# A change to a kernel

A Trainium2 kernel in raw Bass. Each change is traced through the code before it is run; then its result is given, and at the end why.

## The inputs

The reference program's inputs, by name, type and shape:

~~~text
L0_attn_x: float32 [4, 1024, 256]
L0_attn_Wc_down: float32 [256, 128]
L0_attn_Wq_up: float32 [128, 256]
L0_attn_Wkv_up: float32 [128, 32]
L0_attn_Wc_proj: float32 [256, 256]
L0_ffn_centroids: float32 [8, 256]
L0_ffn_ln_g: float32 [8, 256]
L0_ffn_ln_b: float32 [8, 256]
L0_ffn_W1: float32 [8, 256, 1024]
L0_ffn_b1: float32 [8, 1024]
L0_ffn_W2: float32 [8, 1024, 256]
L0_ffn_b2: float32 [8, 256]
~~~

## The kernel

This version passes the check below. Parts that the changes do not touch are left out, as marked.

~~~python
from contextlib import ExitStack
import concourse.bass as bass
import concourse.mybir as mybir
F32 = mybir.dt.float32
BF16 = mybir.dt.bfloat16
I32 = mybir.dt.int32
U32 = mybir.dt.uint32
ALU = mybir.AluOpType
ACT = mybir.ActivationFunctionType
AX = mybir.AxisListType.X
ds = bass.ds
P = 128
B, T, D = 4, 1024, 256
NTOK = B * T
NT = NTOK // P
TB = T // P
NH, HD = 16, 16
LAT = D // 2
GH = 4
NG = NH // GH
NQ = 512
QC = T // NQ
DC = D // P
EPS = 1e-5
SCALE = 1.0 / HD ** 0.5
LOWEST = -3.0e38
E, F = 8, 1024
FC = F // P
NPAR = 2 * DC + FC
NS = NT + E - 1
QPART = (0, 0, 0, 1, 1, 2)
KPART = (0, 1, 2, 0, 1, 0)
NR = len(QPART) * HD
KR = NR + 3
NB = B * NG
LATE = E - 2
QT = 4
RX = 4
OBT = 8
STEPS = [(c, j, max(0, j - c * (NQ // P)) * P) for c in range(QC) for j in range((c + 1) * (NQ // P))]
DIAG = [s for s, (c, j, off) in enumerate(STEPS) if j >= c * (NQ // P)]
LAST = len(STEPS) - 1
C0 = NQ // P - 1
PER = [max(1, NQ // (NQ - off) // 2 * 2) if NQ - off <= NQ // 2 else 1 for _, _, off in STEPS]
UNITS = [[tuple(range(h, h + per)) for h in range(0, GH, per)] for per in PER]
UNIT_AT = [sum(len(u) for u in UNITS[:s]) for s in range(len(STEPS) + 1)]
NU = UNIT_AT[-1]
RB = 4
RING = 4
STB = 3
SUMS = {0: (10,), 1: (11,), 3: (0,), 4: (1, 2), 5: (3,), 7: (4,), 8: (5,), 9: (6,), 10: (7,), 11: (8, 9)}
def unit_of(bank, s):
    w = NQ - STEPS[s][2]
    return bank[:, 0:PER[s] * w].rearrange("p (h q) -> p h q", h=PER[s])
BW = NQ // P
MS = GH * BW
def max_units(c):
    rows = [(h, i) for h in range(GH) for i in range(c * BW, (c + 1) * BW)]
    whole = [(h, i, k, NQ, (k + 1) * BW == i + 1) for h, i in rows for k in range((i + 1) // BW)]
    rests = [(h, i, (i + 1) // BW, (i + 1) % BW * P, True) for h, i in rows if (i + 1) % BW]
    pairs = []
    while rests:
        one = rests.pop(0)
        mate = next(k for k, two in enumerate(rests) if two[3] == NQ - one[3])
        pairs.append([one, rests.pop(mate)])
    return [[m] for m in whole] + pairs
SETS = [max_units(c) for c in range(QC)]
MAXES = SETS[0] + SETS[1]
NM = len(MAXES)
SET_FIRST = [0, len(SETS[0])]
SET_LAST = [len(SETS[0]) - 1, NM - 1]
M_STEPS = 4
FIRST = ("q00", "k", "q01", "q10", "q11")
FIRST_AT = {2: ("q00",), 3: ("k", "q01"), 4: ("q10", "q11")}
PIECES = {"q00": (0, 2), "q01": (0, 6), "k": (1, 3), "q10": (2, 2), "q11": (2, 6)}
ORDER = list(PIECES)
VALUES_AT = (1, 8)
KEYS_AT = (1, 9)
def piece_no(b, name):
    return (b - 1) * len(ORDER) + ORDER.index(name)
def rows_of(name):
    return 2 * QC * HD if name == "k" else P
LEAD = 38
EARLY = 22
MLAT = 5
def schedule():
    cols = [0.0]
    for n in range(NB):
        for s, (_, _, off) in enumerate(STEPS):
            for heads in UNITS[s]:
                cols.append(cols[-1] + len(heads) * (NQ - off) / NQ)
    c0 = cols[UNIT_AT[C0 + 1]]
    def reached(x):
        return EARLY + x * (c0 + LEAD - EARLY) / c0 if x < c0 else x + LEAD
    marks = []
    for r in range(NB):
        for n in range(NM):
            marks.append((NM * r + n, ("max", r, n)))
        for c in range(QC):
            marks.append((NM * r + SET_LAST[c] + MLAT + 0.5, ("m", r, c)))
    marks.append((SET_LAST[0] + 0.3, ("values", 0, None)))
    for b in range(1, B):
        for name, (g, s) in PIECES.items():
            marks.append((reached(cols[NU * (NG * (b - 1) + g) + UNIT_AT[s]]) + 0.2, ("piece", b, name)))
        g, s = VALUES_AT
# ... lines 106 to 108 left out
    at = [sum(v < reached(x) for v, _ in marks) for x in cols]
    return events, at
EVENTS, EVENT_AT = schedule()
FOLD_AT = 6
DONE = []
# ... lines 114 to 118 left out
DONE_AT = [DONE.index(event) + 1 for event in range(len(EVENTS))]
def beyond(t, start):
    return not isinstance(t, int) or t > start
def inside(t, end):
    return not isinstance(t, int) or t < end
def past(eng, sem, n):
    if beyond(n, 0):
        eng.wait_ge(sem, n)
def alone(eng, spare):
    eng.sem_inc(spare, 1)
def build(nc, x, Wc_down, Wq_up, Wkv_up, Wc_proj, centroids, ln_g, ln_b, W1, b1, W2, b2, out):
    nc.disable_value_cache = True
    with ExitStack() as ctx:
        sb = lambda name, shape, dt=F32: ctx.enter_context(nc.sbuf_tensor(name, shape, dt))
        sem = lambda name: ctx.enter_context(nc.semaphore(name))
        x1_rows = nc.dram_tensor("x1_rows", (NTOK, D), F32, kind="Internal").ap()
        W1s = sb("W1s", [P, DC, E * F])
        ident = sb("ident", [P, P])
        identb = sb("identb", [P, P], BF16)
        eps = sb("eps", [P, 1])
        IDX = sb("IDX", [P, NS], I32)
        EX = sb("EX", [P, NS], I32)
# ... lines 141 to 145 left out
        Y = sb("Y", [P, NT * D])
        LT = sb("LT", [P, NTOK])
        LX = sb("LX", [P, NT, E])
# ... lines 149 to 152 left out
        PT = sb("PT", [P, NPAR, E])
# ... lines 154 to 156 left out
        G = thirds[0:E, 0:NPAR * P]
# ... lines 158 to 162 left out
        first_x = [sem(f"first_x{t}") for t in range(8)]
        attention(nc, eps, eps2, spare, xv, Wc_down, Wq_up, Wkv_up, Wc_proj, centroids, ident, identb, Y, W1s, w1_v, w1_in,
                  W2s, w2_v, w2_in, LT, LX, Wpx, xr_in, x1_rows, causal, thirds, lg, G, (ln_g, ln_b, b1),
                  (below, ones, ints, intp), IDX, EX, PT)
        experts(nc, spare, b2, ident, eps, eps2, Y, W1s, w1_in, W2s, w2_in, x1_rows, LT, IDX, EX, PT, first_x, out)
def load_w2(sp, W2s, w2_v, w2_in, e):
    sp.dma_start(W2s[:, e, :].rearrange("p (c d) -> p c d", c=FC), w2_v[e]).then_inc(w2_in, 16)
def gather_first(pool, Y, x1_rows, IDX, first_x, t):
    pool.indirect_dma_start(out=Y[:, t * D:(t + 1) * D], out_offset=None, in_=x1_rows[:, :],
                            in_offset=bass.IndirectOffsetOnAxis(ap=IDX[:, t:t + 1], axis=0),
                            bounds_check=NTOK - 1, oob_is_err=False).then_inc(first_x[t], 16)
def rows_in(LT, k):
    return LT[:, k * QT * D:(k + 1) * QT * D].rearrange("p (i d) -> p i d", d=D)
def attention(nc, eps, eps2, spare, xv, Wc_down, Wq_up, Wkv_up, Wc_proj, centroids, ident, identb, Y, W1s, w1_v, w1_in,
              W2s, w2_v, w2_in, LT, LX, Wpx, xr_in, x1_rows, causal, thirds, lg, G, params, masks, IDX, EX, PT):
    below, ones, ints, intp = masks
    with ExitStack() as ctx:
        sb = lambda name, shape, dt=F32: ctx.enter_context(nc.sbuf_tensor(name, shape, dt))
        sem = lambda name: ctx.enter_context(nc.semaphore(name))
        psum = lambda name, shape, dt=F32: ctx.enter_context(nc.psum_tensor(name, shape, dt))
        Wq = sb("Wq", [P, D])
        WqT = sb("WqT", [P, NG, HD, GH])
        Wkv = sb("Wkv", [P, 2 * HD])
        Q = W2s[:, 0:4, :].rearrange("p e f -> p (e f)").bitcast(BF16)\
            .rearrange("p (g c h q) -> p g c h q", g=NG, c=QC, h=GH)
        room_kv = sb("room_kv", [P, 4 * NQ])
        K = [room_kv[:, k * T // 2:(k + 1) * T // 2].bitcast(BF16) for k in range(2)]
        V = [room_kv[:, T + k * 2 * TB * HD:T + (k + 1) * 2 * TB * HD].rearrange("p (j d u) -> p j d u", j=TB, u=2)
             for k in range(2)]
        T3 = thirds[:, 0:T].bitcast(BF16).rearrange("p (n t) -> p n t", n=2)
        T1, T2 = (W2s[:, E - 1, k * T:(k + 1) * T].bitcast(BF16).rearrange("p (n t) -> p n t", n=2) for k in range(2))
        K1, K2, K3 = (thirds[0:2 * QC * HD, T + k * NQ // 2:T + (k + 1) * NQ // 2].bitcast(BF16) for k in range(3))
        R1 = sb("R1", [P, NQ])
        MP = [sb(f"MP{k}", [P, QC + 1, MS]) for k in range(2)]
        mx = sb("mx", [P, MS])
        mr = sb("mr", [P, 2, MS])
        NMX = [sb(f"NMX{c}", [P, 3, MS], BF16) for c in range(QC)]
        MT = [sb(f"MT{c}", [3 * MS, P], BF16) for c in range(QC)]
# ... lines 201 to 208 left out
        def parts(name):
            if name == "k":
                return [t[:, :] for t in (K1, K2, K3)]
            c = int(name[-1])
            return [t[:, int(name[1]), c * NQ:(c + 1) * NQ] for t in (T1, T2, T3)]
        def weights(name):
            half = 2 * int(name[1])
            return WqT[:, half:half + 2, :, :].rearrange("p g d h -> p (g d h)")
        def piece(pe, b, name, bank):
            if name == "k":
                for c in range(QC):
                    last = pe.matmul(bank[2 * c * HD:2 * (c + 1) * HD, :], Wkv[:, :],
                                     LT[:, b * T + c * NQ:b * T + (c + 1) * NQ], start=True, stop=True)
                return last
            c = int(name[-1])
            return pe.matmul(bank, weights(name), LT[:, b * T + c * NQ:b * T + (c + 1) * NQ], start=True, stop=True)
        def send_keys(sp, b, part):
            for r in range(len(KPART)):
                for c in range(QC):
                    if KPART[r] == part:
                        sp.dma_start(K[b % 2][r * HD:(r + 1) * HD, c * NQ:(c + 1) * NQ],
                                     (K1, K2, K3)[part][2 * c * HD:(2 * c + 1) * HD, :]).then_inc(k_in, 16)
        def send_queries(sp, g, part):
            half, quarter = divmod(g, 2)
            rows = slice(quarter * GH * HD, (quarter + 1) * GH * HD)
            for r in range(len(QPART)):
                for c in range(QC):
                    if QPART[r] == part:
                        sp.dma_start(Q[r * HD:(r + 1) * HD, g, c, :, :].rearrange("d h q -> d (h q)"),
                                     (T1, T2, T3)[part][rows, half, c * NQ:(c + 1) * NQ]).then_inc(q_in[g], 16)
        bank = psum("bank", [P, 8, NQ])
        W = QT * D
        X = Y
        XN = [W1s[:, 0, (2 + k) * F:(3 + k) * F].rearrange("p (i d) -> p i d", i=QT) for k in range(2)]
        XT = [W1s[:, c, e * F:(e + 1) * F].rearrange("p (c t) -> p c t", c=DC) for c, e in ((1, 2), (1, 3), (0, 5))]
        Wd = W1s[:, 0, 4 * F:4 * F + DC * LAT].rearrange("p (c n) -> p c n", c=DC)
        LC = W1s[:, 0, 4 * F + D:4 * F + D + NQ]
        Cn = W1s[0:E, 0, 4 * F + D + NQ:5 * F]
        SD = sb("SD", [P, NT])
        CT = sb("CT", [P, DC, 2 * HD])
# ... lines 249 to 285 left out
        HT = QT - 1
        def x_of(t, i):
            return X[:, t * W + i * D:t * W + (i + 1) * D]
        def normalise(eng, t, i):
            return eng.tensor_scalar(XN[t % 2][:, i, :], x_of(t, i), mv[t % 3][:, i, 0:1], rs[t % 3][:, i:i + 1],
                                     ALU.subtract, ALU.mult)
        def spot(name):
            i = FIRST.index(name)
            return i, room[i % 2][0:rows_of(name), :], left[i][0:rows_of(name), :]
# ... lines 295 to 303 left out
            def made(name, part):
                sp.wait_ge((first1, first2, first3)[part], FIRST.index(name) + 1)
# ... lines 306 to 311 left out
        def norm_gpsimd(pool):
            pool.memset(ident[:, :], 0.0).then_inc(masks_made, 1)
            pool.memset(identb[:, :], 0.0).then_inc(masks_made, 1)
            pool.memset(causal[:, :], 0.0).then_inc(masks_made, 1)
# ... lines 316 to 327 left out
            def third(name):
                i, _, rest = spot(name)
                pool.wait_ge(first2, i + 1)
                pool.tensor_tensor(parts(name)[2], rest, parts(name)[1], ALU.subtract).then_inc(first3, 1)
# ... lines 332 to 348 left out
        def x_logits(dve, b):
            dve.wait_ge(lx_folded, b + 1)
            tiles = slice(b * TB, (b + 1) * TB)
            dve.tensor_tensor(LX[:, tiles, :].rearrange("p (h i) e -> p h i e", h=2),
                              lxp[b][:, 0:TB * E].rearrange("p (i h e) -> p h i e", i=QT, h=2),
                              SD[:, tiles].rearrange("p (h i) -> p h i", h=2).unsqueeze(3)
                              .broadcast_to([P, 2, QT, E]), ALU.mult).then_inc(lx_done, 1)
# ... lines 356 to 358 left out
            def statistics(t, k):
                dve.wait_ge(x_in[t], 16)
                for i in range(QT):
                    last = dve.bn_stats(st[k][:, i, :], x_of(t, i))
                last.then_inc(stats, 1)
                dve.wait_ge(stats, t + 1)
                past(dve, xn_dve, HT * (t - 2))
                past(dve, xn_pool, (QT - HT) * (t - 2))
                for i in range(QT):
                    last = dve.bn_aggr(mv[k][:, i, :], st[k][:, i, :])
                last.then_inc(aggr, 1)
            def inverse(t, k):
                dve.wait_ge(sd_ready, t + 1)
                past(dve, xn_pool, (QT - HT) * (t - 2))
                dve.reciprocal(rs[k][:, :], SD[:, t * QT:(t + 1) * QT]).then_inc(rstd, 1)
            def centre():
                dve.wait_ge(c_in, 16)
                dve.tensor_reduce(cm[0:E, 0:1], Cn, AX, ALU.add).then_inc(c_step, 1)
                dve.wait_ge(c_step, 1)
                dve.tensor_scalar(cm[0:E, 1:2], cm[0:E, 0:1], -1.0 / D, None, ALU.mult).then_inc(c_step, 1)
                dve.wait_ge(c_step, 2)
                dve.tensor_scalar(Cn, Cn, cm[0:E, 1:2], None, ALU.add).then_inc(c_step, 1)
            def remainder(name):
                i, bank, rest = spot(name)
                dve.wait_ge(first1, i + 1)
                dve.tensor_tensor(rest, bank, parts(name)[0], ALU.subtract).then_inc(first_left, 1)
# ... lines 385 to 403 left out
        def down(pe, t):
            pe.wait_ge(xt_copied, t + 1)
            past(pe, lt_copied, t)
            for c in range(DC):
                mm = pe.matmul(ltp, Wd[:, c, :], XT[t % 3][:, c, :], start=c == 0, stop=c == DC - 1)
            mm.then_inc(lt_ready, 1)
        def x_parts(pe, b):
            pe.wait_ge(c_copied, 1)
            if 0 < b < B - 1:
                pe.wait_ge(lx_done, b)
            for h in range(2):
                for c in range(DC):
                    at = 32 * (2 * h + c)
                    mm = pe.matmul(lxp[b][at:at + 32, :], CT[:, c, :], XT[(2 * b + h) % 3][:, c, :], start=True, stop=True)
            mm.then_inc(lx_ready, 1)
        def x_fold(pe, b):
            pe.wait_ge(folds, 3)
            pe.wait_ge(lx_copied, b + 1)
            for i in range(QT):
                mm = pe.matmul(lxp[b][:, 2 * E * i:2 * E * (i + 1)], LC[:, i * P:(i + 1) * P],
                               fold[:, :, :].rearrange("p h e -> p (h e)"), start=True, stop=True)
            mm.then_inc(lx_folded, 1)
        def norm_tensor(pe):
            pe.wait_ge(masks_made, 6)
            for _ in range(3):
                pe.matmul(room[0][:, :], ident[:, :], causal[:, :], start=True, stop=True)
            pe.wait_ge(w_in, 48)
            for t in range(N1):
                for i in range(QT):
# ... lines 433 to 436 left out
                    for c in range(DC):
                        last = pe.transpose(xtp[t % 2][:, c, i * P:(i + 1) * P], XN[t % 2][:, i, c * P:(c + 1) * P],
                                            ident[:, :])
                last.then_inc(xt_ready, 1)
                if t == 1:
                    pe.wait_ge(c_step, 3)
                    for c in range(DC):
                        last = pe.transpose(lxp[0][:, c * E:(c + 1) * E], Cn[:, c * P:(c + 1) * P], ident[0:E, 0:E])
                    last.then_inc(c_turned, 1)
                if t:
# ... lines 447 to 461 left out
            def root(t, k):
                act.wait_ge(aggr, t + 1)
                act.activation(SD[:, t * QT:(t + 1) * QT], mv[k][:, :, 1], ACT.Sqrt, bias=eps[:, :]).then_inc(sd_ready, 1)
            def x_copy(b):
                act.wait_ge(lx_ready, b + 1)
                act.activation(LC, lxp[b], ACT.Copy).then_inc(lx_copied, 1)
            def latent(t, k):
                act.wait_ge(lt_ready, t + 1)
                act.activation(LT[:, t * (QT * P):(t + 1) * (QT * P)], ltp, ACT.Copy).then_inc(lt_copied, 1)
            def second(name):
                i, _, rest = spot(name)
                act.wait_ge(first_left, i + 1)
                act.activation(parts(name)[1], rest, ACT.Copy).then_inc(first2, 1)
# ... lines 475 to 483 left out
                                   ACT.Copy).then_inc(c_copied, 1)
                if t:
                    latent(t - 1, (t - 1) % 2)
                if t > 1 and t % 2 == 0:
                    x_copy(t // 2 - 1)
                for name in FIRST_AT.get(t, ()):
                    i, bank, _ = spot(name)
                    act.wait_ge(first_ready, i + 1)
                    act.activation(parts(name)[0], bank, ACT.Copy).then_inc(first1, 1)
                for name in FIRST_AT.get(t - 1, ()):
                    second(name)
                if t + 2 < N1:
                    root(t + 2, (t + 2) % 3)
            latent(N1 - 1, (N1 - 1) % 2)
            x_copy(B - 1)
        PR = [W2s[:, 4 + k, :].rearrange("p (h q) -> p h q", h=GH) for k in range(RB - 1)]
        late = [W1s[:, c, LATE * F:E * F].rearrange("p (h q) -> p h q", h=GH) for c in range(DC)]
        PR.append(late[0])
        OS, DEN = [late[1][:, c, :] for c in range(QC)], [late[1][:, QC + c, :] for c in range(QC)]
        RC = [sb(f"RC{c}", [P, 2 * GH * NQ // P]) for c in range(QC)]
        den_rows = nc.dram_tensor("den_rows", (QC, 2 * GH, NQ), F32, kind="Internal").ap()
        YT = Y[:, :].rearrange("p (c t) -> p c t", c=DC)
        ST = [bank[:, k, :] for k in range(STB)]
        OB = bank[:, STB, :]
        ring = [bank[:, k, :] for k in (6, 7, 5, 4)]
        ring_ready = sem("ring_ready")
        ring_done = sem("ring_done")
        part1 = sem("part1")
        part2 = sem("part2")
        part3 = sem("part3")
        m_in = [[sem(f"m_in{g}_{c}") for c in range(QC)] for g in range(NG)]
        merged = sem("merged")
        m_step = sem("m_step")
        nmx_ready = sem("nmx_ready")
        st_ready = sem("st_ready")
        exp_done = sem("exp_done")
        masked = sem("masked")
        pv_done = sem("pv_done")
        o_copied = sem("o_copied")
        o_out = [sem(f"o_out{c}") for c in range(QC)]
        inverted = sem("den_inverted")
        den_out = [sem(f"den_out{c}") for c in range(QC)]
        den_in = [sem(f"den_in{c}") for c in range(QC)]
        normed = sem("normed")
        wp_in = sem("wp_in")
        wp_step = sem("wp_step")
        wp_turned = sem("wp_turned")
        NQD = NT // QT
        rows = [rows_in(LT, k) for k in range(RX)]
        YC = Y[:, :].rearrange("p (c t) -> p c t", c=DC)
        square = [R1[:, k * D:(k + 1) * D] for k in range(2)]
        ssq = sb("ssq", [P, NT])
        sd2 = sb("sd2", [P, NT])
        rs2 = sb("rs2", [P, NT])
        nt = [sb(f"nt{k}", [P, NT]) for k in range(3)]
# ... lines 539 to 546 left out
        ROOT = 5
        SOON = 4
# ... lines 549 to 551 left out
        TE = NT + 1
        used = [0]
        def carve(*shape):
            size = 1
            for k in shape:
                size *= k
            at = used[0]
            used[0] += size
            assert used[0] <= 4 * NQ
            flat = room_kv[:, at:at + size]
            if len(shape) == 2:
                return flat.rearrange("p (a b) -> p a b", a=shape[0])
            return flat
        iota = carve(2 * NT)
        first_slot = carve(NT)
# ... lines 567 to 570 left out
        OH = carve(E * TE // 2).bitcast(BF16).rearrange("p (e t) -> p e t", e=E)
# ... lines 572 to 576 left out
        tiles = carve(E)
# ... lines 578 to 585 left out
        exf = carve(NS)
        exc = R1[:, 0:NS * (E - 1)].rearrange("p (s e) -> p s e", e=E - 1)
        NQT = NT // OBT
        counts_q = Y[:, 0:OBT * P // 2].bitcast(BF16).rearrange("p (q t) -> p q t", t=OBT)
        counts_a = Y[:, NQ:NQ + OBT * NS // 2].bitcast(BF16).rearrange("p (a t) -> p a t", t=OBT)
        TQ = Y[:, 2 * NQ:2 * NQ + NT * P // 2].bitcast(BF16).rearrange("p (q t) -> p q t", t=NT)
        TA = Y[:, 6 * NQ:6 * NQ + NT * 3 * NS // 2].bitcast(BF16).rearrange("p (k a t) -> p k a t", k=3, t=NT)
# ... lines 593 to 603 left out
        def over(ap, shape, axis):
            return ap.unsqueeze(axis).broadcast_to(shape)
        def half_of(t):
            first = QT if t % 2 == 0 else 0
            return bank[:, first:first + QT, :]
        def pj(n):
            return half_of(n // QT)[:, n % QT, :]
        def route_sync(sp, store, spread):
            for t in range(NQD):
                k = t % RX
                sp.wait_ge(x1_ready, QT * (t + 1))
                sp.dma_start(x1v[:, t * QT:(t + 1) * QT, :], rows[k]).then_inc(x1_out[k], 16)
                if t == 0:
                    store(NB - 1, 1)
# ... lines 618 to 621 left out
                if 0 < t <= NQD - RX:
                    sp.wait_ge(x1_out[t - 1], 16)
                    sp.dma_start(rows[t - 1], xv[:, (t - 1 + RX) * QT:(t + RX) * QT, :]).then_inc(xr_in[t - 1], 16)
            for e in range(LATE, E):
                sp.dma_start(W1s[:, :, e * F:(e + 1) * F], w1_v[e]).then_inc(w1_in, 16)
# ... lines 627 to 630 left out
        MADE = 15
# ... lines 632 to 669 left out
        def route_scalar(act):
            for t in range(NQD):
                for n in range(QT * t, QT * (t + 1)):
                    act.wait_ge(pj_ready, n + 1)
                    past(act, squared, n - 1)
                    act.activation(square[n % 2], pj(n)[:, 0:D], ACT.Square,
                                   accum_out=ssq[:, n:n + 1]).then_inc(squared, 1)
                act.wait_ge(squared, QT * (t + 1))
                act.activation(sd2[:, t * QT:(t + 1) * QT], ssq[:, t * QT:(t + 1) * QT], ACT.Sqrt, bias=eps[:, :],
                               scale=1.0 / D).then_inc(sd2_ready, 1)
        def route_vector(dve, begin, end):
            def logits(t):
                cols = slice(t * QT, (t + 1) * QT)
                dve.wait_ge(lg_step, 2 * t + 1)
                dve.tensor_tensor(lg[:, cols, :], tl[t % 2][:, :, :], LX[:, cols, :], ALU.add).then_inc(lg_step, 1)
            for t in range(begin, end):
                cols = slice(t * QT, (t + 1) * QT)
                n = ROOT * t
                dve.wait_ge(sd2_ready, t + 1)
# ... lines 689 to 706 left out
                for i in range(QT):
                    row = rows[t % RX][:, i, :]
                    dve.scalar_tensor_tensor(out=row, in0=pj(t * QT + i)[:, 0:D],
                                             scalar=nt[0][:, t * QT + i:t * QT + i + 1], in1=row,
# ... lines 711 to 713 left out
        def sort_tensor(pe):
            pe.wait_ge(par_in, 48)
            pe.wait_ge(x1_ready, NT - QT)
            for k in range(NPAR):
                last = pe.transpose(ptp[:, k * E:(k + 1) * E], G[:, k * P:(k + 1) * P], ident[0:E, 0:E])
            last.then_inc(par_t, 1)
            pe.wait_ge(made, MADE)
# ... lines 721 to 729 left out
        def sort_scalar(act):
            act.wait_ge(par_t, 1)
            act.activation(PT[:, :, :].rearrange("p k e -> p (k e)"), ptp, ACT.Copy)
# ... lines 733 to 745 left out
        def sort_vector(dve):
            n = [4]
            def then(ins):
                n[0] += 1
                ins.then_inc(rt, 1)
                dve.wait_ge(rt, n[0])
# ... lines 752 to 770 left out
            for h in range(NQT):
                ts = slice(h * OBT, (h + 1) * OBT)
                dve.tensor_tensor(TA[:, 0, :, ts], over(af[:, ts], [P, NS, OBT], 1), counts_a,
                                  ALU.is_equal).then_inc(eq_ready, 1)
                dve.tensor_tensor(TQ[:, :, ts], over(bf[:, ts], [P, P, OBT], 1), counts_q,
                                  ALU.is_equal).then_inc(tables_ready, 1)
                dve.wait_ge(eq_ready, h + 1)
                dve.tensor_scalar(TA[:, 1, :, ts], TA[:, 0, :, ts], part, None, ALU.mult).then_inc(tables_ready, 1)
                dve.tensor_tensor(TA[:, 2, :, ts], TA[:, 0, :, ts], over(backward[:, ts], [P, NS, OBT], 1),
                                  ALU.mult).then_inc(tables_ready, 1)
            then(dve.tensor_tensor(exc, over(iota[:, 0:NS], [P, NS, E - 1], 2), over(tend[:, 0:E - 1], [P, NS, E - 1], 1),
                                   ALU.is_ge))
            then(dve.tensor_reduce(exf, exc, AX, ALU.add))
            then(dve.tensor_copy(EX[:, :], exf))
            dve.wait_ge(sl_ready, 1)
            then(dve.tensor_scalar(tok, slp[:, 0:NS], -1.0, float(NTOK), ALU.mult, ALU.add))
            dve.scalar_tensor_tensor(out=IDX[:, :], in0=slp[:, NS:2 * NS], scalar=-float(P), in1=tok,
                                     op0=ALU.mult, op1=ALU.add)
        block = ctx.enter_context(nc.Block())
        def parts_sent(eng, b, name):
            if name == "k":
                eng.wait_ge(k_in, 16 * QC * len(QPART) * b)
            else:
                for g in (2 * int(name[1]), 2 * int(name[1]) + 1):
                    eng.wait_ge(q_in[g], 16 * QC * len(QPART) * b)
        @block.tensor
        def _(pe):
            def values(b, bank):
                for j in range(TB):
                    last = pe.matmul(bank[:, j * HD:(j + 1) * HD], LT[:, b * T + j * P:b * T + (j + 1) * P],
                                     Wkv[:, HD:2 * HD], start=True, stop=True)
                return last
            def neg_max(r, c, bank):
                pe.wait_ge(nmx_ready, QC * r + c + 1)
                return pe.transpose(bank[0:3 * MS, 0:P // 2].bitcast(BF16), NMX[c][:, :, :], identb[:, :])
            def maxes(r, n, bank):
                b, g = divmod(r, NG)
                if n == 0:
                    pe.wait_ge(k_in, 16 * QC * len(QPART) * (b + 1))
                    pe.wait_ge(q_in[g], 16 * QC * len(QPART) * (b + 1))
                at = 0
                for h, i, k, w, _ in MAXES[n]:
                    last = pe.matmul(bank[:, at:at + w], Q[0:NR, g, i // BW, h, i % BW * P:(i % BW + 1) * P],
                                     K[b % 2][0:NR, k * NQ:k * NQ + w], start=True, stop=True)
                    at += w
                return last
            def event(k):
                kind, a, b = EVENTS[k]
                if k >= RING:
                    pe.wait_ge(ring_done, DONE_AT[k - RING])
                bank = ring[k % RING]
                if kind == "max":
                    last = maxes(a, b, bank)
                elif kind == "m":
                    last = neg_max(a, b, bank)
                elif kind == "values":
# ... lines 827 to 830 left out
            def scores(n, s, u):
                c, j, off = STEPS[s]
                b, g = divmod(n, NG)
                if u == UNIT_AT[s] and j == 0:
                    pe.wait_ge(m_in[g][c], 16 * (b + 1))
# ... lines 836 to 843 left out
            def pv(n, s):
# ... lines 845 to 852 left out
                if s == 0 and n % NG == 0:
                    pe.wait_ge(ring_done, DONE_AT[EVENTS.index(("values", n // NG, None))])
                for h in range(GH):
                    last = pe.matmul(OB[32 * h:32 * h + 32, off:NQ],
# ... lines 857 to 870 left out
            for n in range(NB):
                for s in range(len(STEPS)):
# ... lines 873 to 881 left out
                    if n == NB - 1 and s == 5:
                        pe.wait_ge(ring_done, len(DONE))
                        pe.wait_ge(wp_step, 4)
                        for c in range(DC):
                            for k in range(DC):
                                last = pe.transpose(ring[0][:, (DC * c + k) * P:(DC * c + k + 1) * P],
                                                    Wpx[:, c, k * P:(k + 1) * P], ident[:, :])
                        last.then_inc(wp_turned, 1)
                    if n == NB - 1 and s == 7:
                        pe.wait_ge(wp_step, 5)
                        for c in range(DC):
                            for k in range(DC):
                                last = pe.matmul(ring[1][:, c * E:(c + 1) * E], R1[:, (DC * c + k) * P:(DC * c + k + 1) * P],
                                                 CT[:, k, 0:E], start=k == 0, stop=k == DC - 1)
                        last.then_inc(wp_turned, 1)
# ... lines 897 to 901 left out
        def _(act):
            def second(b, name):
                act.wait_ge(ring_done, DONE_AT[EVENTS.index(("piece", b, name))])
                parts_sent(act, b, name)
                act.activation(parts(name)[1], R1[0:rows_of(name), :], ACT.Copy).then_inc(part2, 1)
            def out_copy(n, c):
                act.wait_ge(pv_done, len(STEPS) * n + (LAST if c else C0) + 1)
                past(act, o_out[c], 32 * n)
                act.activation(OS[c], OB[:, :], ACT.Copy).then_inc(o_copied, 1)
            norm_scalar(act)
            for n in range(NB):
                b, g = divmod(n, NG)
                for s, (c, j, off) in enumerate(STEPS):
                    t = len(STEPS) * n + s
                    if s == 2 and n:
                        out_copy(n - 1, 1)
                    for u in range(UNIT_AT[s], UNIT_AT[s + 1]):
                        heads = UNITS[s][u - UNIT_AT[s]]
                        act.wait_ge(st_ready, NU * n + u + 1)
                        if u == UNIT_AT[s] and t >= RB:
                            act.wait_ge(pv_done, t - RB + 1)
                        act.activation(PR[t % RB][:, heads[0]:heads[-1] + 1, off:NQ], unit_of(ST[(NU * n + u) % STB], s),
                                       ACT.Exp, scale=SCALE).then_inc(exp_done, 1)
                    if s == C0 + 3:
                        out_copy(n, 0)
                    for name in PIECES:
                        if (g, s - 1) == PIECES[name] and b < B - 1:
                            second(b + 1, name)
            out_copy(NB - 1, 1)
            route_scalar(act)
            sort_scalar(act)
        @block.vector
        def _(dve):
            def first_part(k, b, name):
                parts_sent(dve, b, name)
                dve.tensor_copy(parts(name)[0], ring[k % RING][0:rows_of(name), :]).then_inc(part1, 1)
            def residual(k):
                _, b, name = EVENTS[k]
                dve.wait_ge(part1, piece_no(b, name) + 1)
                dve.wait_ge(part3, piece_no(b, name))
                rows = rows_of(name)
                dve.tensor_tensor(R1[0:rows, :], ring[k % RING][0:rows, :], parts(name)[0], ALU.subtract)\
                   .then_inc(ring_done, 1)
            def values(k, b):
                v = ring[k % RING][:, 0:TB * HD].rearrange("p (j d) -> p j d", j=TB)
                past(dve, pv_done, len(STEPS) * NG * (b - 1))
                dve.tensor_copy(V[b % 2][:, :, :, 0], v).then_inc(ring_done, 1)
            def max_rows(k, r, c):
                b, g = divmod(r, NG)
                if r:
                    dve.wait_ge(m_in[(r - 1) % NG][c], 16 * ((r - 1) // NG + 1))
                dve.tensor_copy(MT[c][:, :], ring[k % RING][0:3 * MS, 0:P // 2].bitcast(BF16)).then_inc(ring_done, 1)
            def take_max(k, r, n):
                done = DONE_AT[k]
                chunks = MAXES[n]
                if n in SET_FIRST and r >= 2:
                    dve.wait_ge(nmx_ready, QC * (r - 2) + SET_FIRST.index(n) + 1)
                if any(chunk[-1] for chunk in chunks):
                    past(dve, ring_done, done - 2)
                at = 0
                for h, i, key, w, diag in chunks:
                    c = i // BW
                    dst = MP[r % 2][:, c + key, h * BW + i % BW:h * BW + i % BW + 1]
                    src = ring[k % RING][:, at:at + w]
                    if diag:
                        op = dve.tensor_tensor_reduce(junk[:, done % 2, at:at + w], src, causal[:, NQ - w:NQ], 1.0, LOWEST,
                                                      ALU.add, ALU.max, dst)
                    else:
                        op = dve.tensor_reduce(dst, src, AX, ALU.max)
                    at += w
                op.then_inc(ring_done, 1)
            def merge(k, r):
                dve.wait_ge(ring_done, DONE_AT[k])
                past(dve, nmx_ready, QC * r)
                dve.tensor_tensor(mx[:, :], MP[r % 2][:, 1, :], MP[r % 2][:, 2, :], ALU.max).then_inc(merged, 1)
            def inverse(n, c):
                dve.wait_ge(o_out[c], 32 * (n + 1))
                dve.reciprocal(RC[c][:, :], RC[c][:, :]).then_inc(inverted, 1)
            def centre_rows():
                dve.wait_ge(wp_in, 16)
                dve.tensor_reduce(cm[:, 0:DC], Wpx[:, :, 0:D], AX, ALU.add).then_inc(wp_step, 1)
                dve.wait_ge(wp_step, 1)
                dve.tensor_scalar(cm[:, DC:2 * DC], cm[:, 0:DC], -1.0 / D, None, ALU.mult).then_inc(wp_step, 1)
                dve.wait_ge(wp_step, 2)
                for c in range(DC):
                    dve.tensor_scalar(Wpx[:, c, 0:D], Wpx[:, c, 0:D], cm[:, DC + c:DC + c + 1], None, ALU.add)\
                       .then_inc(wp_step, 1)
# ... lines 989 to 1012 left out
            for n in range(NB):
                for s in range(len(STEPS)):
# ... lines 1015 to 1017 left out
                    if n == NB - 1 and s == 7:
                        dve.wait_ge(wp_turned, 1)
                        dve.tensor_copy(R1[:, :], ring[0]).then_inc(wp_step, 1)
                    if n == NB - 1 and s == 8:
                        dve.wait_ge(wp_turned, 2)
                        dve.tensor_copy(Wpx[:, :, D:D + E], ring[1][:, 0:DC * E].rearrange("p (c e) -> p c e", c=DC))\
                            .then_inc(wp_step, 1)
                    if s == C0 + 6 and n % 2:
# ... lines 1026 to 1033 left out
        def _(pool):
            def third(b, name, left):
                pool.wait_ge(part2, piece_no(b, name) + 1)
                parts_sent(pool, b, name)
                _, p2, p3 = parts(name)
                pool.tensor_tensor(p3, left, p2, ALU.subtract).then_inc(part3, 1)
            def split_max(r, c):
                k = EVENTS.index(("max", r, SET_LAST[c]))
                pool.wait_ge(ring_done, DONE_AT[k])
                if r:
                    pool.wait_ge(ring_ready, EVENTS.index(("m", r - 1, c)) + 1)
# ... lines 1045 to 1049 left out
                def then(op):
                    step[0] += 1
                    op.then_inc(m_step, 1)
                    pool.wait_ge(m_step, base + step[0])
# ... lines 1054 to 1060 left out
            def normalise(n, c):
                b, g = divmod(n, NG)
                pool.wait_ge(den_in[c], 16 * (n // 2 + 1))
                y = YT[:, g // 2, b * T + c * NQ:b * T + (c + 1) * NQ]
                pool.tensor_tensor(y, y, DEN[c], ALU.mult).then_inc(normed, 1)
            def splits(lo, hi):
                for k in range(lo, hi):
                    kind, r, n = EVENTS[k]
                    if kind == "max" and n in SET_LAST:
                        split_max(r, SET_LAST.index(n))
# ... lines 1071 to 1095 left out
        def _(sp):
            def keys(b):
                for part, made in enumerate((part1, part2, part3)):
                    sp.wait_ge(made, piece_no(b, "k") + 1)
                    send_keys(sp, b, part)
            def queries(b, g):
                for part, made in enumerate((part1, part2, part3)):
                    if b:
                        sp.wait_ge(made, piece_no(b, f"q{g // 2}1") + 1)
                    send_queries(sp, g, part)
            def send_max(r, c):
                b, g = divmod(r, NG)
                sp.wait_ge(ring_done, DONE_AT[EVENTS.index(("m", r, c))])
                sp.dma_start(Q[NR:NR + 3, g, c, :, :].rearrange("a h q -> a (h q)"), MT[c][:, :]).then_inc(m_in[g][c], 16)
            def send_out(n, c):
                b, g = divmod(n, NG)
                sp.wait_ge(o_copied, QC * n + c + 1)
                rows = slice(g % 2 * GH * HD, (g % 2 + 1) * GH * HD)
                y = YT[rows, g // 2, b * T + c * NQ:b * T + (c + 1) * NQ]
                sp.dma_start(y, OS[c][0:P:2, :]).then_inc(o_out[c], 16)
                past(sp, den_out[c], 16 * (n // 2))
                sp.dma_start(RC[c][rows, :], OS[c][1:P:2 * HD, :]).then_inc(o_out[c], 16)
            def store_den(n, c):
                sp.wait_ge(inverted, n // 2 * QC + c + 1)
                past(sp, den_in[c], 16 * (n // 2))
                sp.dma_start(den_rows[c], RC[c][:, :]).then_inc(den_out[c], 16)
            def spread_den(n, c):
                sp.wait_ge(den_out[c], 16 * (n // 2 + 1))
                past(sp, normed, (n // 2 - 1) * QC + c + 1)
                sp.dma_start(DEN[c], den_rows[c].unsqueeze(1).broadcast_to([2 * GH, HD, NQ])).then_inc(den_in[c], 16)
            def sends(lo, hi):
                for k in range(lo, hi):
                    kind, r, c = EVENTS[k]
                    if kind == "m":
                        send_max(r, c)
# ... lines 1131 to 1187 left out
def experts(nc, spare, b2, ident, eps, eps2, Y, W1s, w1_in, W2s, w2_in, x1_rows, LT, IDX, EX, PT, first_x, out):
    with ExitStack() as ctx:
        sb = lambda name, shape, dt=F32: ctx.enter_context(nc.sbuf_tensor(name, shape, dt))
        sem = lambda name: ctx.enter_context(nc.semaphore(name))
        psum = lambda name, shape, dt=F32: ctx.enter_context(nc.psum_tensor(name, shape, dt))
        RING = 8
        FH = F // NQ
        b2s = sb("b2s", [P, E * D])
        XG = sb("XG", [P, D])
        X1, XF = Y[:, 0:RING * D], Y[:, RING * D:2 * RING * D]
        XN = sb("XNf", [P, D])
        XNT = sb("XNT", [P, 2 * DC * P])
        WS = LT[:, 0:DC * F].rearrange("p (c f) -> p c f", c=DC)
        HT = [LT[:, DC * F + k * F:DC * F + (k + 1) * F].rearrange("p (f t) -> p f t", f=FC) for k in range(2)]
        z0 = sb("z0", [P, D])
        z1 = sb("z1", [P, D])
        on = sb("on", [P, D])
        O = sb("O", [P, D])
# ... lines 1206 to 1237 left out
        AHEAD = 3
        block = ctx.enter_context(nc.Block())
        def expert(eng, t):
            return eng.value_load(EX[0:1, ds(t, 1)], min_val=0, max_val=E - 1)
        def norms_of(t):
            have = [k for k, u in enumerate((t - 1, t + AHEAD)) if 0 <= u < NS]
            return have[0], have[-1] + 1
        def steps(eng, step, first, end):
            for t in range(first):
                step(t, t % 2)
            with eng.Fori(0, (end - first) // 2) as t2:
                for i in range(first, first + 2):
                    step(2 * t2 + i, i % 2)
            for t in range(first + (end - first) // 2 * 2, NS):
                step(t, t % 2)
        def ring(buf, t):
            return buf[:, ds((t % RING) * D, D)]
        @block.sync
        def _(sp):
            sp.wait_ge(first_x[1], 16)
            sp.dma_start(b2s[:, :], b2.rearrange("(u e) d -> u (e d)", u=1).broadcast_to([P, E * D])).then_inc(b2_in, 16)
        @block.gpsimd
        def _(pool):
            def gather(t):
                pool.wait_ge(x1_kept, t)
                alone(pool, spare)
                pool.tensor_copy(ig[:, :], IDX[:, ds(t, 1)]).then_inc(ig_set, 1)
                pool.wait_ge(ig_set, t - RING + 1)
                alone(pool, spare)
                pool.indirect_dma_start(out=XG[:, :], out_offset=None, in_=x1_rows[:, :],
                                        in_offset=bass.IndirectOffsetOnAxis(ap=ig[:, :], axis=0),
                                        bounds_check=NTOK - 1, oob_is_err=False).then_inc(gathered, 16)
            def keep(t):
                pool.wait_ge(gathered, 16 * (t - RING + 1))
                alone(pool, spare)
                pool.tensor_copy(ring(X1, t), XG[:, :]).then_inc(x1_kept, 1)
            def scatter(t):
                past(pool, scattered, 16 * t)
                alone(pool, spare)
                pool.tensor_copy(io[:, :], IDX[:, ds(t, 1)]).then_inc(io_set, 1)
                pool.wait_ge(io_set, t + 1)
                pool.wait_ge(o_ready, t + 1)
                alone(pool, spare)
                pool.indirect_dma_start(out=out.rearrange("b t d -> (b t) d"),
                                        out_offset=bass.IndirectOffsetOnAxis(ap=io[:, :], axis=0),
                                        in_=O[:, :], in_offset=None,
                                        bounds_check=NTOK - 1, oob_is_err=False).then_inc(scattered, 16)
            for t in range(RING):
                gather_first(pool, Y, x1_rows, IDX, first_x, t)
            pool.memset(XG[:, :], 0.0).then_inc(zeroed, 1)
            pool.wait_ge(zeroed, 1)
            for t in range(RING):
                pool.wait_ge(first_x[t], 16)
                pool.sem_inc(x1_kept, 1)
            gather(RING)
            scatter(0)
            with pool.Fori(1, NS - RING) as t:
                keep(t + RING - 1)
                gather(t + RING)
                scatter(t)
            keep(NS - 1)
            with pool.Fori(NS - RING, NS) as t:
                scatter(t)
            pool.wait_ge(scattered, 16 * NS)
        @block.tensor
        def _(pe):
            def turn_x(t):
                pe.wait_ge(xn_ready, t + 1)
                past(pe, xnt_ready, DC * t)
                for c in range(DC):
                    last = pe.transpose(xp[:, c * P:(c + 1) * P], XN[:, c * P:(c + 1) * P], ident[:, :])
                last.then_inc(xt_ready, 1)
            def up(t, k, halves=range(FH)):
                pe.wait_ge(xnt_ready, DC * (t + 1))
                for i in halves:
                    pe.wait_ge(ws_ready, FH * t + i + 1)
                    for f in range(FC // FH):
                        at = (i * (FC // FH) + f) * P
                        for c in range(DC):
                            mm = pe.matmul(hp[k][i][:, f, :], WS[:, c, at:at + P], XNT[:, (k * DC + c) * P:(k * DC + c + 1) * P],
                                           start=c == 0, stop=c == DC - 1)
                    mm.then_inc(h_ready, 1)
            def down(t, k, e):
                past(pe, z0_ready, t)
                pe.wait_ge(relued, FC * (t + 1))
                for f in range(FC):
                    mm = pe.matmul(yp[:, :], HT[k][:, f, :], W2s[:, ds(e, 1), f * D:(f + 1) * D],
                                   start=f == 0, stop=f == FC - 1)
                mm.then_inc(y_ready, 1)
            def step(t, k):
                e = expert(pe, t)
                if inside(t + 1, NS):
                    up(t + 1, 1 - k)
                if inside(t + 2, NS):
                    turn_x(t + 2)
                down(t, k, e)
            turn_x(0)
            up(0, 0, (0,))
            turn_x(1)
            up(0, 0, (1,))
            pe.wait_ge(w2_in, 16 * E)
            steps(pe, step, 1, NS - 2)
        @block.scalar
        def _(act):
            def roots(t, lo, hi):
                act.wait_ge(aggr, t + AHEAD + 1)
                last = act.activation(sd[:, lo:hi], mv[:, lo:hi, 1], ACT.Sqrt, bias=eps[:, :])
                if hi == 2:
                    last = act.activation(sd[:, 2:3], mv[:, 1, 1:2], ACT.Sqrt, bias=eps2[:, :], scale=1.0 + EPS)
                last.then_inc(rooted, 1)
            def copy_w(t):
                e = expert(act, t)
                for i in range(FH):
                    past(act, h_ready, FH * (t - 1) + i + 1 if beyond(t, 0) else 0)
                    act.activation(WS[:, :, i * NQ:(i + 1) * NQ], W1s[:, :, ds(e * F + i * NQ, NQ)], ACT.Copy)\
                       .then_inc(ws_ready, 1)
            def relu(t, k):
                e = expert(act, t)
                past(act, y_ready, t - 1)
                for i in range(FH):
                    act.wait_ge(h_ready, FH * t + i + 1)
                    for f in range(FC // FH):
                        ff = i * (FC // FH) + f
                        act.activation(HT[k][:, ff, :], hp[k][i][:, f, :], ACT.Relu,
                                       bias=PT[:, 2 * DC + ff, ds(e, 1)]).then_inc(relued, 1)
            def step(t, k):
                roots(t, *(norms_of(t) if isinstance(t, int) else (0, 2)))
                if inside(t + 2, NS):
                    copy_w(t + 2)
                if inside(t + 1, NS):
                    relu(t + 1, 1 - k)
            act.wait_ge(w1_in, 16 * E)
            copy_w(0)
            for t in range(-AHEAD, 0):
                roots(t, *norms_of(t))
            copy_w(1)
            relu(0, 0)
            steps(act, step, 1, NS - AHEAD)
            roots(NS, *norms_of(NS))
        @block.vector
        def _(dve):
            def affine(t, e):
                dve.wait_ge(xt_ready, t + 1)
                past(dve, h_ready, FH * (t - 1))
                for c in range(DC):
                    dve.tensor_scalar(XNT[:, ds((t % 2) * (DC * P) + c * P, P)], xp[:, c * P:(c + 1) * P], PT[:, c, ds(e, 1)],
                                      PT[:, DC + c, ds(e, 1)], ALU.mult, ALU.add).then_inc(xnt_ready, 1)
            def step(t, lo, hi, turn=True):
# ... lines 1386 to 1403 left out
                if lo == 0:
                    dve.wait_ge(z0_ready, c + 1)
                    dve.wait_ge(xf_ready, c + 1)
                    past(dve, on_ready, c)
                    dve.tensor_tensor(z1[:, :], z0[:, :], ring(XF, c), ALU.add).then_inc(z1_ready, 1)
                    dve.wait_ge(z1_ready, c + 1)
                    alone(dve, spare)
# ... lines 1411 to 1423 left out
                def apply(slot, root, dst, src):
                    return dve.tensor_scalar(dst, src, mv[:, slot, 0:1], rs[:, root:root + 1], ALU.subtract, ALU.mult)
# ... lines 1426 to 1428 left out
                if hi == 2:
                    past(dve, xt_ready, a)
                    apply(1, 2, XN[:, :], ring(X1, a)).then_inc(xn_ready, 1)
                    apply(1, 1, ring(XF, a), ring(X1, a)).then_inc(xf_ready, 1)
                if lo == 0:
                    dve.wait_ge(on_ready, c + 1)
                    past(dve, scattered, 16 * c)
                    dve.tensor_tensor(O[:, :], on[:, :], ring(X1, c), ALU.add).then_inc(o_ready, 1)
            for t in range(-AHEAD, 2):
                step(t, *norms_of(t), t + 2 >= 0)
# ... lines 1439 to 1442 left out
_INS = ['L0_attn_x', 'L0_attn_Wc_down', 'L0_attn_Wq_up', 'L0_attn_Wkv_up', 'L0_attn_Wc_proj', 'L0_ffn_centroids',
        'L0_ffn_ln_g', 'L0_ffn_ln_b', 'L0_ffn_W1', 'L0_ffn_b1', 'L0_ffn_W2', 'L0_ffn_b2']
_OUTS = [((4, 1024, 256), 'float32')]
def kernel(**inputs):
# ... lines 1447 to 1452 left out
    for name in _INS:
        a = _np.ascontiguousarray(inputs[name])
        arrays[f"in_{name}_dram"] = a
        args.append(nc.dram_tensor(f"in_{name}_dram", a.shape, _mybir.dt.from_np(a.dtype), kind="ExternalInput").ap())
    for i, (shape, dtype) in enumerate(_OUTS):
        dt = _mybir.dt.from_np(_np.dtype(dtype))
        args.append(nc.dram_tensor(f"out_{i}_dram", shape, dt, kind="ExternalOutput").ap())
# ... lines 1460 to 1464 left out
~~~

## The check

Each version is built for the chip and then run in the instruction-level simulator with its race detector on. The run must end, and the outputs must be finite and agree with the reference within bounds. A version can fail by a data race, a semaphore race, a deadlock, NaN or inf, wrong values, a read of memory that it has not written, or a refusal by the build. The simulator fills memory that was never written with NaN and refuses most reads of bytes that still belong to an earlier tile.

## Change 1, to the kernel above

~~~diff
--- before.py
+++ after.py
@@ -75,6 +75,7 @@
 PIECES = {"q00": (0, 2), "q01": (0, 6), "k": (1, 3), "q10": (2, 2), "q11": (2, 6)}
 ORDER = list(PIECES)
 VALUES_AT = (1, 8)
+KEPT = 2 * QC * HD
 KEYS_AT = (1, 9)
 def piece_no(b, name):
     return (b - 1) * len(ORDER) + ORDER.index(name)
@@ -508,6 +509,7 @@
         ring = [bank[:, k, :] for k in (6, 7, 5, 4)]
         ring_ready = sem("ring_ready")
         ring_done = sem("ring_done")
+        v_copied = sem("v_copied")
         part1 = sem("part1")
         part2 = sem("part2")
         part3 = sem("part3")
@@ -796,6 +798,14 @@
         @block.tensor
         def _(pe):
             def values(b, bank):
+                if b:
+                    pe.wait_ge(v_copied, b)
+                    for j in range(TB):
+                        c, i = divmod(j, BW)
+                        rows = slice(KEPT + 2 * c * HD, KEPT + 2 * (c + 1) * HD)
+                        last = pe.transpose(bank[:, 2 * j * HD:2 * (j + 1) * HD], R1[rows, i * P:(i + 1) * P],
+                                            ident[rows, rows])
+                    return last
                 for j in range(TB):
                     last = pe.matmul(bank[:, j * HD:(j + 1) * HD], LT[:, b * T + j * P:b * T + (j + 1) * P],
                                      Wkv[:, HD:2 * HD], start=True, stop=True)
@@ -940,10 +950,14 @@
                 dve.wait_ge(part1, piece_no(b, name) + 1)
                 dve.wait_ge(part3, piece_no(b, name))
                 rows = rows_of(name)
+                if name == "k":
+                    dve.tensor_copy(R1[KEPT:KEPT + rows, :], ring[k % RING][0:rows, :]).then_inc(v_copied, 1)
                 dve.tensor_tensor(R1[0:rows, :], ring[k % RING][0:rows, :], parts(name)[0], ALU.subtract)\
                    .then_inc(ring_done, 1)
             def values(k, b):
                 v = ring[k % RING][:, 0:TB * HD].rearrange("p (j d) -> p j d", j=TB)
+                if b:
+                    v = ring[k % RING][:, 0:2 * TB * HD].rearrange("p (j d) -> p j d", j=TB)[:, :, HD:2 * HD]
                 past(dve, pv_done, len(STEPS) * NG * (b - 1))
                 dve.tensor_copy(V[b % 2][:, :, :, 0], v).then_inc(ring_done, 1)
             def max_rows(k, r, c):
~~~

### Trace

1. The diff, hunk by hunk.
- Hunk 1: constant `KEPT = 2 * QC * HD` = 2·2·16 = 64.
- Hunk 2: new semaphore `v_copied`.
- Hunk 3, TensorE `values`: for b > 0, a wait `v_copied >= b`, then 8 transposes from `R1[rows, i*P:(i+1)*P]` with `ident[rows, rows]` into `bank[:, 32j:32j+32]` of the ring bank. These replace the matmuls from `LT`.
- Hunk 4, VectorE `residual`: for "k", a copy of `ring[k % RING][0:64, :]` into `R1[64:128, :]`, incrementing `v_copied`.
- Hunk 5, VectorE `values`: for b > 0, reads 256 columns of the ring bank viewed as [8, 32], keeping columns 16:32.

2. Are the values right when nothing intervenes? `piece` for "k" writes `Wkv[:, :]`ᵀ·`LT` chunk c into bank rows 32c:32c+32. `send_keys` takes rows `2*c*HD:(2*c+1)*HD` as keys, and the old `values` uses `Wkv[:, HD:2*HD]`, so rows 32c+16:32c+32 hold the values, transposed. After the copy these rows sit 64 partitions higher.
- j=0: c=0, i=0, rows 64:96, `R1` columns 0:128, output columns 0:32.
- j=4: c=1, i=0, rows 96:128, columns 0:128, output 128:160.
- j=7: c=1, i=3, rows 96:128, columns 384:512, output 224:256.

Token tile j = 4c+i matches the old `LT[:, b*T + j*P ...]`. Output columns 16:32 of each group are the value features, which hunk 5 selects. The indices agree, and 256 fp32 columns fit one bank.

3. Are the operands legal? `R1` and `ident` are both F32 in SBUF, and the output is F32 in PSUM. Both operands start at partition 64 or 96. The Trainium skill's page "TensorE: Matmul & The Clock Gate" lists 0/32/64/96 as the tile positions and requires them to match the start partitions, which holds. `ident[64:96, 64:96]` is a 32×32 identity block. The same page mentions a hardware bug for quadrant 3, but in a table about column groups; the output here starts at partition 0. Whether the builder accepts an operand at row 96, the Trainium skill does not say. The VectorE copy has one PSUM input at partition 0 and an output at partition 64, both quadrant starts. No printed line shows a refusal. No memory is added.

4. Do the transposes collide in PSUM? j=0..3 use the row tile at 64 and j=4..7 the row tile at 96. All eight write one bank, partitions 0:128, with no semaphore between j=3 and j=4. The Trainium skill's page "PSUM — Partial Sum Buffer" says different row tiles must not access one bank at the same time, that software must synchronise them, and that such writes were measured to raise the collision error. This is a bank conflict, class B, in the new loop itself.

5. Does `v_copied` count correctly? One "k" piece exists for each b = 1, 2, 3, so the value after batch b's copy is b, and `pe.wait_ge(v_copied, b)` names exactly that copy. One incrementer on one engine leaves no ambiguous wait. The write of `R1[64:128]` precedes the transposes' read. The copy's own read of the bank follows `dve.wait_ge(part1, piece_no + 1)`, hence `first_part`. The bank is released by the subtract's `ring_done`, which is later on the same VectorE queue.

6. Can the wait deadlock? `PIECES["k"]` = (1, 3) and `VALUES_AT` = (1, 8), so the "k" mark lies five steps before the values position. The matmuls of "k" are issued earlier in the TensorE stream. The residual waits on `part1` and `part3` of earlier pieces, which do not need the values event on the printed lines. The values mark, `DONE`, the event dispatch and the VectorE event loop are left out (lines 106–108, 114–118, 827–830, 989–1017). No cycle shows in what is printed.

7. Does the copy overwrite live data in `R1`? For b=1 the piece numbers are q00=0, q01=1, k=2, q10=3, q11=4. Residual "k" waits `part3 >= 2`: `third` of q01 is complete. That one waited `part2 >= 2`, so `second` of q01, which read `R1[0:128]`, is complete too. The new write into rows 64:128 is ordered after both readers by `dve.wait_ge(part3, piece_no(b, name))`. The subtract next to it writes rows 0:64, which are disjoint.

8. Who writes `R1[64:128]` after the transposes read it? The next piece is q10, with `rows_of` = P = 128, so its residual writes `R1[0:128, :]`, including the kept rows. Its waits are `part1 >= 4` and `part3 >= 3`. `part3 >= 3` covers `second` and `third` of "k" only, and these are not the TensorE readers. No new wait follows the transposes, so any order must come through the ring events.

9. Position of the events, for b=1. q10 is marked at (g=2, s=2) and values at (g=1, s=8), so values comes first, six steps ahead. TensorE issues the transposes before the q10 matmul. `residual` q10 waits `part1 >= 4`, set by `first_part` q10, which reads the bank that the q10 matmul fills. That needs a `ring_ready` wait in the left-out VectorE loop. The TensorE page cited in step 3 states that matmuls complete in program order, and a transpose is a matmul. The q10 matmul's completion therefore follows the transposes. VectorE also copies the values bank before it reaches q10. On that order the overwrite is safe. The same holds for b=2 and b=3, with piece numbers 7/8 and 12/13. The ordering rests partly on unprinted lines, but the printed marks place values between k and q10.

10. Later users of `R1`. `dve.tensor_copy(R1[:, :], ring[0])` at n = NB−1 follows `wp_turned >= 1`, behind `pe.wait_ge(ring_done, len(DONE))`, so every event is finished. `square` and `exc` come later still. The replaced matmuls carried no waits, so none are lost. The write to `V` keeps `past(dve, pv_done, ...)`.

11. Weighing. Layout, semaphore counts and the reuse of `R1` close on printed lines, the last through `part1` and the event order. One fault remains, from step 4: transposes from rows 64:96 and rows 96:128 write the same ring bank back to back, unsynchronised, at the first b=1 values event. It is present in every schedule, since it lies inside one loop on one engine. A refusal by the build, of the row-96 operand or of the two row tiles in one bank, would be met earlier but is not shown by any printed line. A pass would follow only if the simulator orders these writes by queue. The forecast is a PSUM bank conflict.

Verdict before the run: it fails with a data race (chance of passing: 36 in 100).

### Result

The version failed with a data race.

~~~text
PsumBankConflict: PSUM bank conflict (core 0): PE WRITE(bank) and the earlier PE WRITE(bank) both use PSUM bank 5, partitions 0-31, and nothing orders them: the earlier instruction is PE instruction #424 and engine PE is only synchronized with PE instructions through #410. PSUM collision: two Tensor Engine matmuls from different row tiles (stationary operands at SBUF partitions 64 and 96, tiling mode 32x128) write the same PSUM bank quadrant (partitions 0-127 and 0-127) without ordering. The PE array runs different row tiles of one tiling mode concurrently; on trn2 this is NRT error 1004 (PSUM_COLLISION) at 4 or more fp32 columns per matmul and silently wrong sums at 1-2 columns.
Prior Instruction I-771 :  PE Matmult out=[dt.float32@bank_set+2656:[[4096, 128], [1, 32]]] in=[dt.float32@ident_set+8256:[[128, 32], [1, 32]], dt.float32@R1_set+33152:[[512, 32], [1, 128]]] start_tensor_calc=True stop_tensor_calc=True is_transpose=True tile_size=(32, 128) tile_position=(64, 0) 
Current Instruction I-772 :  PE Matmult out=[dt.float32@bank_set+2688:[[4096, 128], [1, 32]]] in=[dt.float32@ident_set+12384:[[128, 32], [1, 32]], dt.float32@R1_set+49152:[[512, 32], [1, 128]]] start_tensor_calc=True stop_tensor_calc=True is_transpose=True tile_size=(32, 128) tile_position=(96, 0) 
~~~

## Trying a fix

Step 4 found this fault: I-771 is `j=3` at row tile 64, bank columns 96:128; I-772 is `j=4` at row tile 96, columns 128:160. Both write bank 5. One 64-row transpose per `i` keeps every write on one row tile and needs no semaphore.

~~~diff
--- before.py
+++ after.py
@@ -801,8 +801,7 @@
                 if b:
                     pe.wait_ge(v_copied, b)
-                    for j in range(TB):
-                        c, i = divmod(j, BW)
-                        rows = slice(KEPT + 2 * c * HD, KEPT + 2 * (c + 1) * HD)
-                        last = pe.transpose(bank[:, 2 * j * HD:2 * (j + 1) * HD], R1[rows, i * P:(i + 1) * P],
+                    rows = slice(KEPT, 2 * KEPT)
+                    for i in range(BW):
+                        last = pe.transpose(bank[:, i * KEPT:(i + 1) * KEPT], R1[rows, i * P:(i + 1) * P],
                                             ident[rows, rows])
                     return last
@@ -957,8 +956,10 @@
             def values(k, b):
                 v = ring[k % RING][:, 0:TB * HD].rearrange("p (j d) -> p j d", j=TB)
+                dst = V[b % 2][:, :, :, 0]
                 if b:
-                    v = ring[k % RING][:, 0:2 * TB * HD].rearrange("p (j d) -> p j d", j=TB)[:, :, HD:2 * HD]
+                    v = ring[k % RING][:, 0:2 * TB * HD].rearrange("p (i c d) -> p c i d", i=BW, c=QC)[:, :, :, HD:2 * HD]
+                    dst = dst.rearrange("p (c i) d -> p c i d", c=QC)
                 past(dve, pv_done, len(STEPS) * NG * (b - 1))
-                dve.tensor_copy(V[b % 2][:, :, :, 0], v).then_inc(ring_done, 1)
+                dve.tensor_copy(dst, v).then_inc(ring_done, 1)
             def max_rows(k, r, c):
                 b, g = divmod(r, NG)
~~~

All four transposes start at partition 64 with 64 rows, so no second row tile writes the bank. Value feature `d` of tile `4c+i` lands in column `64i+32c+16+d`, which the new view reads into `V` at `j=4c+i`. The 256 columns and all counts stay. The risks are the four-dimensional copy views and the reuse of `R1[64:128]` by `q10`, whose ordering likely rests on a left-out `ring_ready` wait; both look sound. Chance of passing: 85 in 100.

The patched version passed the check.

The run confirms that one row tile clears the conflict and that both four-dimensional views in the VectorE copy line up; the patched version was not run on a chip. The patch cures the fault, adds no wait and keeps the whole change. The alternative, a semaphore between the two groups of four transposes, would have added a wait. The forecast's `ring_ready` wait is a guess at left-out lines; the run reported no race there.

## Why change 1 failed

The message and the Trainium skill's page "PSUM — Partial Sum Buffer" state the same rule: different row tiles of one tiling mode must not write the same bank and quadrant at once, and software must order them. Disjoint columns do not help. That page reports error 1004 from 4 fp32 columns per matmul; these write 32, so a chip would be harmed too (not run). The original matmuls from `LT` spanned all 128 rows and had no second row tile.

The trace in hindsight. Step 4 decided it. Step 11 is false in saying that the reuse of `R1` closes on printed lines: by step 9 it needs a `ring_ready` wait that is left out. Step 1 lists five hunks where the diff has four; the two VectorE edits share the last one. Step 6 is wrong that the residual waits on `part1` of earlier pieces only: `dve.wait_ge(part1, piece_no(b, name) + 1)` also counts the piece's own `first_part`, as step 5 has it. That adds no wait for the values event on the printed lines.

The result settles the two doubts of step 11: the build accepted the operand at partition 96, left open in step 3, and queue order did not count as ordering across row tiles.

Steps 6 and 9 rested on left-out lines: the values mark, `DONE`, the event dispatch and the `ring_ready` wait in the VectorE loop. The failing run got past the `v_copied` wait once and stopped at the transposes behind it, too early to test the rest. The patched version keeps `v_copied` and the copy into `R1[KEPT:KEPT + rows, :]`, and the simulator reported no deadlock or race there. The trace named no second fault.

To carry over. When a change adds TensorE matmuls or transposes on fewer than 128 rows, list each one's operand start partition and output bank. Two different row tiles of one tiling mode writing the same bank and quadrant need a wait on the first write's completion (a semaphore, or an order that already holds through another engine) or an explicit drain before the second, separate banks, or merging into one row tile.
